# Rework of the second layer's tail (transpose, softmax denominator, division, ELU, output norm) interleaved with the next batch's first layer

A Trainium2 kernel in raw Bass, reviewed for correctness before it was run.

## The reference

~~~python
import numpy as np
import jax
import jax.numpy as jnp
def _softmax(x, axis=-1):
    return jax.nn.softmax(x, axis=axis)
def _gelu(x):
    return jax.nn.gelu(x, approximate=True)
def _silu(x):
    return jax.nn.silu(x)
def _sigmoid(x):
    return jax.nn.sigmoid(x)
def _layernorm(x, axis=-1, eps=1e-05):
    m = jnp.mean(x, axis=axis, keepdims=True)
    v = jnp.var(x, axis=axis, keepdims=True)
    return (x - m) / jnp.sqrt(v + eps)
def _scatter_add(tgt, idx, src, axis=0):
    return tgt.at[idx].add(src)
def _segment_sum(src, seg, n):
    return jax.ops.segment_sum(src, seg, n)
kernel_name = 'mk_adj_resnorm_d2_adj_r2_87d675'
def setup_inputs(seed: int=0):
    np.random.seed(seed)
    _w = jnp.asarray
    def _rec_inputs():
        import jax
        import jax.numpy as jnp
        _gk = jax.random.key(seed)
        x = -0.0005207 + 1.001 * jax.random.normal(jax.random.fold_in(_gk, 1), (8, 1024, 128), jnp.float32)
        _a = jax.random.bernoulli(jax.random.fold_in(_gk, 2), 0.0078125, (1024, 1024))
        _a = jnp.logical_or(_a, jnp.swapaxes(_a, -1, -2))
        _a = jnp.logical_or(_a, jnp.eye(1024, dtype=bool))
        adj = _a.astype(jnp.int32)
        return (x, adj)
    x, adj = _rec_inputs()
    def _L0_gnn_setup():
        import jax, jax.numpy as jnp
        import numpy as np
        import math
        CHUNK = 128
        NUM_HEADS = 4
        EPS = 1e-05
        key = jax.random.key(seed)
        ks = jax.random.split(key, 12)
        B, N, F = (4, 1024, 128)
        x = jax.random.normal(ks[0], (B, N, F), dtype=jnp.float32)
        adj_matrix = jax.random.randint(ks[1], (N, N), 0, 2, dtype=jnp.int32)
        s = 1.0 / math.sqrt(F)
        Wq = jax.random.normal(ks[2], (F, F), dtype=jnp.float32) * s
        bq = jnp.zeros((F,), dtype=jnp.float32)
        Wk = jax.random.normal(ks[3], (F, F), dtype=jnp.float32) * s
        bk = jnp.zeros((F,), dtype=jnp.float32)
        Wv = jax.random.normal(ks[4], (F, F), dtype=jnp.float32) * s
        bv = jnp.zeros((F,), dtype=jnp.float32)
        Wo = jax.random.normal(ks[5], (F, F), dtype=jnp.float32) * s
        bo = jnp.zeros((F,), dtype=jnp.float32)
        gamma = jnp.ones((F,), dtype=jnp.float32)
        beta = jnp.zeros((F,), dtype=jnp.float32)
        return {'x': x, 'adj_matrix': adj_matrix, 'Wq': Wq, 'bq': bq, 'Wk': Wk, 'bk': bk, 'Wv': Wv, 'bv': bv, 'Wo': Wo, 'bo': bo, 'gamma': gamma, 'beta': beta}
    _L0_gnn_all = _L0_gnn_setup()
    _L0_gnn_in = {k: v for k, v in _L0_gnn_all.items() if k in ('Wq', 'bq', 'Wk', 'bk', 'Wv', 'bv', 'Wo', 'bo', 'gamma', 'beta')}
    del _L0_gnn_all
    def _L1_gnn_setup():
        import jax, jax.numpy as jnp
        import numpy as np
        ALPHA = 0.2
        key = jax.random.key(seed)
        k1, k2, k3, k4 = jax.random.split(key, 4)
        B, N, Din, Dout = (8, 1024, 128, 128)
        h = jax.random.normal(k1, (B, N, Din), dtype=jnp.float32)
        adj = jax.random.randint(k2, (N, N), 0, 2, dtype=jnp.int32)
        w_bound = float(np.sqrt(6.0 / (Din + Dout)))
        a_bound = float(np.sqrt(6.0 / (2 * Dout + 1)))
        W = jax.random.uniform(k3, (Din, Dout), dtype=jnp.float32, minval=-w_bound, maxval=w_bound)
        a = jax.random.uniform(k4, (2 * Dout, 1), dtype=jnp.float32, minval=-a_bound, maxval=a_bound)
        return {'h': h, 'adj': adj, 'W': W, 'a': a}
    _L1_gnn_all = _L1_gnn_setup()
    _L1_gnn_in = {k: v for k, v in _L1_gnn_all.items() if k in ('W', 'a')}
    del _L1_gnn_all
    return {'x': x, 'adj': adj, 'L0_gnn_Wq': _L0_gnn_in['Wq'], 'L0_gnn_bq': _L0_gnn_in['bq'], 'L0_gnn_Wk': _L0_gnn_in['Wk'], 'L0_gnn_bk': _L0_gnn_in['bk'], 'L0_gnn_Wv': _L0_gnn_in['Wv'], 'L0_gnn_bv': _L0_gnn_in['bv'], 'L0_gnn_Wo': _L0_gnn_in['Wo'], 'L0_gnn_bo': _L0_gnn_in['bo'], 'L0_gnn_gamma': _L0_gnn_in['gamma'], 'L0_gnn_beta': _L0_gnn_in['beta'], 'L1_gnn_W': _L1_gnn_in['W'], 'L1_gnn_a': _L1_gnn_in['a']}
def reference(x, adj, L0_gnn_Wq, L0_gnn_bq, L0_gnn_Wk, L0_gnn_bk, L0_gnn_Wv, L0_gnn_bv, L0_gnn_Wo, L0_gnn_bo, L0_gnn_gamma, L0_gnn_beta, L1_gnn_W, L1_gnn_a):
    import jax
    import jax.numpy as jnp
    def _L0_gnn_ref(x, adj_matrix, Wq, bq, Wk, bk, Wv, bv, Wo, bo, gamma, beta):
        import jax, jax.numpy as jnp
        import numpy as np
        import math
        CHUNK = 128
        NUM_HEADS = 4
        EPS = 1e-05
        B, N, Fin = x.shape
        H = NUM_HEADS
        Dout = Wq.shape[0]
        Dh = Dout // H
        Nc = N // CHUNK
        q = (x @ Wq.T + bq).reshape(B, N, H, Dh).transpose(0, 2, 1, 3)
        k = (x @ Wk.T + bk).reshape(B, N, H, Dh).transpose(0, 2, 1, 3)
        v = (x @ Wv.T + bv).reshape(B, N, H, Dh).transpose(0, 2, 1, 3)
        kc = k.reshape(B, H, Nc, CHUNK, Dh)
        vc = v.reshape(B, H, Nc, CHUNK, Dh)
        scores = jnp.einsum('bhnd,bhjcd->bhnjc', q, kc) / jnp.sqrt(jnp.asarray(Dh, dtype=q.dtype))
        scores = jnp.clip(scores, -10.0, 10.0)
        mask = adj_matrix.reshape(N, Nc, CHUNK)[None, None]
        scores = jnp.where(mask == 0, jnp.asarray(-10.0, scores.dtype), scores)
        attn = jax.nn.softmax(scores, axis=-1)
        ctx = jnp.einsum('bhnjc,bhjcd->bhnd', attn, vc)
        ctx = ctx.transpose(0, 2, 1, 3).reshape(B, N, Dout)
        out = ctx @ Wo.T + bo
        out = out + x
        mu = jnp.mean(out, axis=-1, keepdims=True)
        var = jnp.mean(jnp.square(out - mu), axis=-1, keepdims=True)
        out = (out - mu) * jax.lax.rsqrt(var + EPS) * gamma + beta
        return out
    def _L1_gnn_ref(h, adj, W, a):
        import jax, jax.numpy as jnp
        import numpy as np
        ALPHA = 0.2
        Wh = jnp.matmul(h, W)
        D = W.shape[1]
        e_src = jnp.matmul(Wh, a[:D])
        e_dst = jnp.matmul(Wh, a[D:])
        e = e_src + jnp.swapaxes(e_dst, 1, 2)
        e = jnp.where(e > 0, e, ALPHA * e)
        mask = (adj > 0)[None, :, :]
        e = jnp.where(mask, e, -jnp.inf)
        alpha_w = jax.nn.softmax(e, axis=-1)
        h_prime = jnp.matmul(alpha_w, Wh)
        return jax.nn.elu(h_prime)
    x = _layernorm(x + _L0_gnn_ref(x, adj, L0_gnn_Wq, L0_gnn_bq, L0_gnn_Wk, L0_gnn_bk, L0_gnn_Wv, L0_gnn_bv, L0_gnn_Wo, L0_gnn_bo, L0_gnn_gamma, L0_gnn_beta), axis=-1)
    x = _layernorm(x + _L1_gnn_ref(x, adj, L1_gnn_W, L1_gnn_a), axis=-1)
    return x
_drawn_inputs = setup_inputs
def setup_inputs(seed=0):
    import zlib
    import numpy as np
    out = dict(_drawn_inputs(seed))
    spreads = {'L0_gnn_bq': (0.0, 0.389),
     'L0_gnn_bk': (0.0, 2.0),
     'L0_gnn_bv': (0.0, 0.1),
     'L0_gnn_bo': (0.0, 0.269),
     'L0_gnn_gamma': (1.0, 0.2),
     'L0_gnn_beta': (0.0, 0.1)}
    factors = {}
    for name, (base, spread) in spreads.items():
        noise = np.random.default_rng([zlib.crc32(name.encode()), seed]).standard_normal(out[name].shape)
        drawn = base * np.exp(spread * noise) if base else spread * noise
        out[name] = jnp.asarray(drawn.astype(out[name].dtype))
    for name, factor in factors.items():
        out[name] = (out[name] * factor).astype(out[name].dtype)
    return out
~~~

## The kernel before

This version passed the check below.

Parts that the change does not touch are left out, as marked.

~~~python
import math
from contextlib import ExitStack
import numpy as np
import concourse.bass as bass
from concourse import mybir
F32 = mybir.dt.float32
F32R = mybir.dt.float32r
BF16 = mybir.dt.bfloat16
U8 = mybir.dt.uint8
I32 = mybir.dt.int32
ALU = mybir.AluOpType
ACT = mybir.ActivationFunctionType
AX = mybir.AxisListType
P = 128
HEADS = 4
SCORE_CLIP = 10.0
NEG_SLOPE = 0.2
LN_EPS = 1e-5
TINY = 1e-30
NEG_BIG = -1e30
def build(nc, x, adj, Wq, bq, Wk, bk, Wv, bv, Wo, bo, gamma, beta, W1, a1, out):
    B, N, F = x.shape
    assert F == P and N % P == 0
    NT = N // P
    DH = F // HEADS
    HALF = 512
    NH = N // HALF
    Q = 4
    NQ = N // Q
    assert NT * Q == DH and NT == 8
    SCALE = 1.0 / math.sqrt(DH)
    LO = float(np.exp(np.float32(-SCORE_CLIP)))
    HI = float(np.exp(np.float32(SCORE_CLIP)))
    E_SLOTS = 3
    LAG = 2
    P_SLOTS = 2 * HEADS
    SEL_ROWS = NT * Q * P // N
    EARLY = 4
    CUT = 6
    GROUPS = ((0, 1), (2, 3), (4, 5), (6, 7))
    with ExitStack() as ctx:
        def sb(name, shape, dt=F32):
            return ctx.enter_context(nc.sbuf_tensor(name, shape, dt))
        def sem(name):
            return ctx.enter_context(nc.semaphore(name))
# ... lines 46 to 84 left out
        m_tmp = sb("m_tmp", [P, NT])
        den = sb("den", [P, NT])
        shift_col = m_tmp
        q_hi = u_sb[:, 0, :].bitcast(F32R)
# ... lines 89 to 104 left out
        h_exp = u_sb[:, 5, :]
        h1 = u_sb[:, 6, :]
        den_sb = u_sb[:, 7, :]
        z1 = u_sb[:, 7, :]
        out_sb = u_sb[:, 7, :]
        ps = [ctx.enter_context(nc.psum_tensor(f"ps{n}", [P, N], F32)) for n in range(2)]
        ps_u = ctx.enter_context(nc.psum_tensor("ps_u", [P, N], F32))
        ps_rest = ctx.enter_context(nc.psum_tensor("ps_rest", [P, N], F32))
# ... lines 113 to 118 left out
        b_loaded = sem("b_loaded")
        adj_loaded = [sem(f"adj_loaded{t}") for t in range(NT)]
        ident_ready = sem("ident_ready")
        memsets = sem("memsets")
        consts = sem("consts")
        sel_ready = sem("sel_ready")
        adj_cmp = sem("adj_cmp")
        adj_ps = sem("adj_ps")
        clip_made = sem("clip_made")
        keep_act = sem("keep_act")
        keep_dve = sem("keep_dve")
        wT_ps = sem("wT_ps")
        wT_ready = sem("wT_ready")
        wa_ps = sem("wa_ps")
        wa_ready = sem("wa_ready")
        bo_ready = sem("bo_ready")
        x_loaded = sem("x_loaded")
        xT_ps = sem("xT_ps")
        xT_ready = sem("xT_ready")
        q_ps = sem("q_ps")
        k_ps = sem("k_ps")
        v_ps = sem("v_ps")
        hi_ready = sem("hi_ready")
        lo_ready = sem("lo_ready")
        v_ready = sem("v_ready")
        q_stacked = sem("q_stacked")
        k_stacked = [sem(f"k_stacked{h}") for h in range(HEADS)]
        scores_ready = sem("scores_ready")
        exp_ready = sem("exp_ready")
        probs_ready = sem("probs_ready")
        u_ready = sem("u_ready")
        u_saved = sem("u_saved")
        sums_done = sem("sums_done")
        r_chain = sem("r_chain")
        r_split = sem("r_split")
        r_ps = sem("r_ps")
        u_scaled = sem("u_scaled")
        added = sem("added")
        o_ps = sem("o_ps")
        xb_ready = sem("xb_ready")
        var_ready = sem("var_ready")
        rstd_ready = sem("rstd_ready")
        act_chain = sem("act_chain")
        dve_chain = sem("dve_chain")
        shift_ready = sem("shift_ready")
        x1_ready = sem("x1_ready")
        x1_more = sem("x1_more")
        x1T_ps = sem("x1T_ps")
        x1T_ready = sem("x1T_ready")
        wh_ps = sem("wh_ps")
        drow_ps = sem("drow_ps")
        sd_ps = sem("sd_ps")
        wh_ready = sem("wh_ready")
        m_ready = sem("m_ready")
        mrow_ps = sem("mrow_ps")
        slope_ready = sem("slope_ready")
        shifted = sem("shifted")
        exp1_ready = sem("exp1_ready")
        probs1_ready = sem("probs1_ready")
        h_ps = sem("h_ps")
        hT_ready = sem("hT_ready")
        den_ready = sem("den_ready")
        den_ps = sem("den_ps")
        hp_ps = sem("hp_ps")
        den_inv = sem("den_inv")
        h1_ready = sem("h1_ready")
        elu_exp = sem("elu_exp")
        out_ready = sem("out_ready")
        out_stored = sem("out_stored")
        ADDS = sum(len(g) - 1 for g in GROUPS) + 1
        DVE_CHAIN = 22
        ACT_CHAIN = 4
        def adds_before(j):
            return sum(1 for g in GROUPS for c in g[1:] if c < j)
        TAIL_PE = {4: "turn", 6: "den"}
        TAIL_ACT = {3: "save", 7: "divide", 9: "elu", 19: "rstd"}
        TAIL_DVE = {3: "den", 6: "inverse", 9: "residual", 11: "elu", 13: "stats0", 15: "stats1",
                    17: "variance", 21: "out0", 23: "out1"}
        HELD = {6: (6,), 8: (7, 8, 9)}
        DVE_KEEPS = (0, 2, 4, 6)
        MAX_TILES = (range(0, 6), range(6, NT))
        block = ctx.enter_context(nc.Block())
        @block.sync
        def _(sp):
            sp.dma_start(x_sb[:], x[0].rearrange("(t p) f -> p t f", p=P)).then_inc(x_loaded, 16)
            for n, w in enumerate((Wq, Wk, Wv, Wo, W1)):
                sp.dma_start(w_nat[n], w).then_inc(w_loaded, 16)
            sp.dma_start(a_sb[:, 0:1], a1[0:P, :]).then_inc(b_loaded, 16)
            sp.dma_start(a_sb[:, 1:2], a1[P:2 * P, :]).then_inc(out_stored, 16)
            for t in range(NT):
                sp.dma_start(adj_i[t], adj[t * P:(t + 1) * P, :]).then_inc(adj_loaded[t], 16)
            def stack(i):
                def copies(st, src, quad, h, done):
                    sp.dma_start(st[quad * DH:(quad + 1) * DH, h, :].bitcast(F32),
                                 src[h * DH:(h + 1) * DH, :].bitcast(F32)).then_inc(done, 16)
                for src, quads, done in ((q_hi, (0, 2), hi_ready), (q_lo, (1, 3), lo_ready)):
                    sp.wait_ge(done, i * 2 + 1)
                    for quad in quads:
                        for h in range(HEADS):
                            copies(q_st, src, quad, h, q_stacked)
                sp.wait_ge(hi_ready, i * 2 + 2)
                sp.wait_ge(lo_ready, i * 2 + 2)
                for h in range(HEADS):
                    for quad in range(4):
                        copies(k_st, k_hi if quad < 2 else k_lo, quad, h, k_stacked[h])
            def batch(i, last):
                if not last:
                    sp.wait_ge(xb_ready, i * 2 + 2)
                    sp.dma_start(x_sb[:], x[bass.ds(i + 1, 1)].rearrange("a (t p) f -> p (a t) f", p=P)
                                 ).then_inc(x_loaded, 16)
                    stack(i + 1)
                sp.wait_ge(out_ready, i + 1)
                sp.dma_start(out[bass.ds(i, 1)].rearrange("a (t p) f -> p (a t) f", p=P),
                             out_sb.rearrange("p (t f) -> p t f", f=F)).then_inc(out_stored, 16)
            stack(0)
            with sp.Fori(0, B - 1) as i:
                batch(i, False)
            batch(B - 1, True)
            sp.wait_ge(out_stored, 16 * B + 16)
        @block.gpsimd
        def _(pool):
            pool.memset(ident[:], 0.0).then_inc(memsets, 1)
            pool.memset(ident_bf[:], 0.0).then_inc(memsets, 1)
            pool.wait_ge(memsets, 2)
            for m in (ident, ident_bf):
                pool.affine_select(out=m[:], in_=m[:], compare_op=ALU.not_equal, fill=1.0, base=0,
                                   pattern=[[-1, P]], channel_multiplier=1).then_inc(ident_ready, 1)
            pool.memset(eps_col[:], LN_EPS).then_inc(consts, 1)
            pool.memset(lo_col[:], LO).then_inc(consts, 1)
            pool.memset(ones32[:], 1.0).then_inc(consts, 1)
            pool.memset(quad_first[:], 0.0).then_inc(memsets, 1)
            pool.memset(one_hot[:], 0.0).then_inc(memsets, 1)
            pool.memset(sel_flat, 0.0).then_inc(memsets, 1)
            pool.wait_ge(memsets, 5)
            pool.memset(one_hot[:, DH - 1:DH], 1.0).then_inc(consts, 1)
            sel_v = sel_flat.rearrange("p a (k h d) -> p (a k) h d", h=HEADS, d=DH)
            pool.affine_select(out=sel_v, in_=sel_v, compare_op=ALU.not_equal, fill=1.0, base=0,
                               pattern=[[-1, NT * Q], [-DH, HEADS], [0, DH]], channel_multiplier=1
                               ).then_inc(consts, 1)
            for h in range(HEADS):
                pool.wait_ge(consts, 5 + h)
                pool.memset(quad_first[h * DH:h * DH + 1, :], 1.0).then_inc(consts, 1)
            pool.wait_ge(bo_ready, 1)
# ... lines 262 to 271 left out
        def _(act):
# ... lines 273 to 278 left out
            act.wait_ge(wT_ps, 1)
            act.activation(w_t[:, 0:4, :].rearrange("p a f -> p (a f)"), ps_u[:, 0:4 * F], ACT.Copy
                           ).then_inc(wT_ready, 1)
            act.activation(w_t[:, 4, :], ps_u[:, 4 * F:5 * F], ACT.Copy).then_inc(wT_ready, 1)
            def rstd_of(i, k, step):
                act.wait_ge(var_ready, i * 3 + k + 1)
# ... lines 285 to 288 left out
            def save_xT(i):
                act.wait_ge(xT_ps, i + 1)
                act.activation(xT[:], ps[0][:], ACT.Copy).then_inc(xT_ready, 1)
            def high_parts(i):
                act.wait_ge(q_ps, i + 1)
# ... lines 294 to 296 left out
            def save_v(i):
                act.wait_ge(v_ps, i + 1)
                act.activation(v_sb[:].rearrange("p t f -> p (t f)"), ps_u[:], ACT.Copy
                               ).then_inc(v_ready, 1)
            def first_layer(i, tail):
                def save_u(j, half):
                    act.wait_ge(u_ready, i * NT * NH + j * NH + half + 1)
                    if half == 0:
                        if j == 5 and tail:
                            act.wait_ge(out_ready, i)
                        elif j == NT - 1:
                            act.wait_ge(out_stored, i * 16 + 16)
                    act.activation(u_sb[:, j, half * HALF:(half + 1) * HALF],
                                   ps_u[:, half * HALF:(half + 1) * HALF], ACT.Copy).then_inc(u_saved, 1)
                for g in range(NT * HEADS):
                    act.wait_ge(scores_ready, i * NT * HEADS + g + 1)
                    if g >= E_SLOTS:
                        act.wait_ge(probs_ready, i * NT * HEADS + g - E_SLOTS + 1)
                    elif tail:
                        act.wait_ge(probs1_ready, i * NT - (NT - 1 - g) % E_SLOTS)
                    act.activation(e_sb[:, g % E_SLOTS, :], ps[g % 2][:], ACT.Exp, scale=SCALE
                                   ).then_inc(exp_ready, 1)
                    if tail and g in TAIL_ACT:
                        second_end(i - 1, TAIL_ACT[g])
                    j, half = divmod(g - 2 * HEADS - LAG + 1, HEADS)
                    if j >= 0 and half < NH:
                        save_u(j, half)
                saved = max(0, NT * HEADS - 2 * HEADS - LAG + 1)
                for j in range(NT):
                    for half in range(NH):
                        if j * HEADS + half >= saved:
                            save_u(j, half)
            def layers(i, last):
                if not last:
                    save_xT(i + 1)
                rstd_of(i, 0, 1)
                if not last:
                    high_parts(i + 1)
                    save_v(i + 1)
                rstd_of(i, 1, 2)
                act.wait_ge(shift_ready, i + 1)
                for t in range(NT // 2, NT):
                    ins = act.activation(x1[:, t, :], z0[:, t * P:(t + 1) * P], ACT.Identity,
                                         bias=shift_col[:, t:t + 1], scale=rstd_col[:, t:t + 1])
                ins.then_inc(x1_more, 1)
                for half in range(NH):
                    s = slice(half * HALF, (half + 1) * HALF)
                    act.wait_ge(x1T_ps, i * 2 + half + 1)
                    act.activation(x1T[:, s], ps_u[:, s], ACT.Copy).then_inc(x1T_ready, 1)
                act.wait_ge(wh_ps, i + 1)
                act.activation(wh, ps[1][:], ACT.Copy).then_inc(wh_ready, 1)
                def exp1(t):
                    act.wait_ge(shifted, i * NT + t + 1)
                    act.activation(e_sb[:, t % E_SLOTS, :], e_sb[:, t % E_SLOTS, :], ACT.Exp
                                   ).then_inc(exp1_ready, 1)
                for t in range(NT):
                    if t >= E_SLOTS:
                        act.wait_ge(probs1_ready, i * NT + t - E_SLOTS + 1)
                    for n, which in enumerate(((0, HALF), (HALF, N)) if t == 0 else ((0, N),)):
                        s = slice(*which)
                        if t == 0:
                            act.wait_ge(mrow_ps, i * 3 + n + 1)
                        ins = act.activation(e_sb[:, t % E_SLOTS, s], ps[0][:, s], ACT.Identity,
                                             bias=d_slope[:, t:t + 1])
                    ins.then_inc(slope_ready, 1)
                    if t:
                        exp1(t - 1)
                exp1(NT - 1)
            def second_end(i, step):
                if step == "save":
                    act.wait_ge(h_ps, i * 2 + 2)
                    act.activation(hT, ps_u[:], ACT.Copy).then_inc(hT_ready, 1)
                elif step == "divide":
                    act.wait_ge(hp_ps, i + 1)
                    act.wait_ge(den_inv, i + 1)
                    for t in range(NT):
                        ins = act.activation(h1[:, t * P:(t + 1) * P], ps_u[:, t * P:(t + 1) * P],
                                             ACT.Identity, scale=den[:, t:t + 1])
                    ins.then_inc(h1_ready, 1)
                elif step == "elu":
                    act.wait_ge(h1_ready, i + 1)
                    act.activation(h_exp, h1, ACT.Relu, scale=-1.0).then_inc(act_chain, 1)
                    act.wait_ge(act_chain, i * ACT_CHAIN + 3)
                    act.activation(h_exp, h_exp, ACT.Exp, scale=-1.0).then_inc(elu_exp, 1)
                elif step == "rstd":
                    rstd_of(i, 2, 4)
            save_xT(0)
            act.wait_ge(consts, 5 + HEADS)
            act.activation(sel[:].rearrange("p k m -> p (k m)"),
                           sel_flat.rearrange("p a c -> p (a c)"), ACT.Copy).then_inc(sel_ready, 1)
            act.wait_ge(b_loaded, 7 * 16)
            high_parts(0)
            save_v(0)
            act.wait_ge(sel_ready, 1)
            for t in range(NT):
                q = slice(t * P, (t + 1) * P)
                for m, dst, bias, scale in ((0, clip_t, lo_col[:], HI), (1, keep_t, 0.0, 255.0)):
                    if m and t in DVE_KEEPS:
                        continue
                    act.wait_ge(adj_ps, 2 * t + m + 1)
                    act.activation(dst[:, :, q], adj_t(m, t).rearrange("p (c q) -> p c q", q=P),
                                   ACT.Identity, bias=bias, scale=scale
                                   ).then_inc(keep_act if m else clip_made, 1)
            first_layer(0, False)
            with act.Fori(0, B - 1) as i:
                layers(i, False)
                first_layer(i + 1, True)
            layers(B - 1, True)
            for step in TAIL_ACT.values():
                second_end(B - 1, step)
        @block.tensor
        def _(pe):
            pe.wait_ge(ident_ready, 2)
            pe.wait_ge(w_loaded, 5 * 16)
            for n in range(5):
                mm = pe.transpose(ps_u[:, n * F:(n + 1) * F], w_nat[n], ident[:])
            mm.then_inc(wT_ps, 1)
            def turn_x(i):
                pe.wait_ge(x_loaded, i * 16 + 16)
                for t in range(NT):
                    mm = pe.transpose(ps[0][:, t * P:(t + 1) * P], x_sb[:, t, :], ident[:])
                mm.then_inc(xT_ps, 1)
            def queries_keys(i):
                if isinstance(i, int) and i == 0:
                    pe.wait_ge(wT_ready, 2)
                pe.wait_ge(xT_ready, i + 1)
                for n, (dst, done) in enumerate(((ps[1], q_ps), (ps[0], k_ps))):
                    for half in range(NH):
                        s = slice(half * HALF, (half + 1) * HALF)
                        mm = pe.matmul(dst[:, s], w_t[:, n, :], xT[:, s], start=True, stop=True)
                    mm.then_inc(done, 1)
            def values(i):
                for t in range(NT):
                    mm = pe.matmul(ps_u[:, t * P:(t + 1) * P], xT[:, t * P:(t + 1) * P], w_t[:, 2, :],
                                   start=True, stop=True)
                mm.then_inc(v_ps, 1)
            def scores(i, j, h, tail):
                g = j * HEADS + h
                if g == 0:
                    if tail:
                        pe.wait_ge(slope_ready, i * NT)
                    else:
                        pe.wait_ge(lo_ready, i * 2 + 2)
                    pe.wait_ge(q_stacked, i * 4 * HEADS * 16 + 4 * HEADS * 16)
                elif g == 1:
                    if tail:
                        pe.wait_ge(shifted, i * NT)
                else:
                    pe.wait_ge(exp_ready, i * NT * HEADS + g - 1)
                if j == 0:
                    pe.wait_ge(k_stacked[h], i * 4 * 16 + 4 * 16)
                for half in range(NH):
                    s = slice(half * HALF, (half + 1) * HALF)
                    mm = pe.matmul(ps[g % 2][:, s], k_st[:, h, j * P:(j + 1) * P], q_st[:, h, s],
                                   start=True, stop=True)
                mm.then_inc(scores_ready, 1)
            def first_layer(i, tail):
                def probs(j, h):
                    return p_sb[:, (j * HEADS + h) % P_SLOTS, :]
                def times_v(j, half):
                    if j:
                        pe.wait_ge(u_saved, i * NT * NH + (j - 1) * NH + half + 1)
                    elif half == 0:
                        pe.wait_ge(v_ready, i + 1)
                        if tail:
                            pe.wait_ge(h1_ready, i)
                    s = slice(half * HALF, (half + 1) * HALF)
                    for h in range(HEADS):
                        d = slice(h * DH, (h + 1) * DH)
                        mm = pe.matmul(ps_u[d, s], v_sb[:, j, d], probs(j, h)[:, s], start=True, stop=True)
                    mm.then_inc(u_ready, 1)
                def sums(j, quarters):
                    if quarters[0] == 0:
                        pe.wait_ge(probs_ready, i * NT * HEADS + (j + 1) * HEADS)
                    for c in quarters:
                        k = j * Q + c
                        for h in range(HEADS):
                            mm = pe.matmul(chunk_sums[j >= CUT][h * DH:(h + 1) * DH, :],
                                           one_hot[:, DH - 1 - k:2 * DH - 1 - k],
                                           probs(j, h)[:, c * NQ:(c + 1) * NQ],
                                           start=(k in (0, CUT * Q)), stop=(k in (CUT * Q - 1, NT * Q - 1)),
                                           skip_group_check=True)
                    if k in (CUT * Q - 1, NT * Q - 1):
                        mm.then_inc(sums_done, 1)
                for g in range(EARLY if tail else 0, NT * HEADS + HEADS + LAG, 2):
                    if g < NT * HEADS:
                        for n in (g, g + 1):
                            scores(i, n // HEADS, n % HEADS, tail)
                    if tail and g in TAIL_PE:
                        second_end(i - 1, TAIL_PE[g])
                    for n in (HELD.get(g) if tail and g in HELD else (g, g + 1)):
                        j, piece = divmod(n - HEADS - LAG, HEADS)
                        if j == NT - 1 and piece % 2 == 0:
                            if piece == 0:
                                pe.wait_ge(r_split, i * 2 + 1)
                                pe.wait_ge(exp_ready, (i + 1) * NT * HEADS)
                                for k in range(3):
                                    inverse_sums(i, k)
                            else:
                                inverse_sums(i, 3)
                        if j >= 0 and piece < 2:
                            sums(j, (2 * piece, 2 * piece + 1))
                        elif j >= 0:
                            times_v(j, piece - 2)
            def inverse_sums(i, j):
                if j == 0:
                    pe.wait_ge(sel_ready, 1)
                if j == CUT:
                    pe.wait_ge(r_split, i * 2 + 2)
                if j >= 2:
                    pe.wait_ge(u_scaled, i * NT + j - 1)
                for c in range(Q):
                    for n in range(2):
                        mm = pe.matmul(ps[j % 2][:, c * NQ:(c + 1) * NQ], sel[:, j * Q + c, :],
                                       r_part[:, int(j >= CUT), n, :], start=(n == 0), stop=(n == 1))
                mm.then_inc(r_ps, 1)
            def layers(i, last):
                def project(n, half):
                    j = GROUPS[n][-1]
                    final = n == len(GROUPS) - 1
                    if half == 0 and n == 0:
                        pe.wait_ge(u_saved, (i + 1) * NT * NH)
                    if half == 0 or final:
                        pe.wait_ge(added, i * ADDS + adds_before(j + 1) + (half if final else 0))
                    for t in range(half * NT // 2, (half + 1) * NT // 2):
                        mm = pe.matmul(ps_u[:, t * P:(t + 1) * P], parts[n][:, t * P:(t + 1) * P],
                                       w_t[:, 3, :], start=(n == 0 and t == half * NT // 2),
                                       stop=final, skip_group_check=True)
                    if final:
                        mm.then_inc(o_ps, 1)
                for j in range(4, NT):
# ... lines 528 to 540 left out
                for half in range(NH):
                    pe.wait_ge((x1_ready, x1_more)[half], i + 1)
                    for t in range(half * NT // 2, (half + 1) * NT // 2):
                        mm = pe.transpose(ps_u[:, t * P:(t + 1) * P], x1[:, t, :], ident[:])
                    mm.then_inc(x1T_ps, 1)
                pe.wait_ge(wa_ready, 1)
# ... lines 547 to 579 left out
                for t in range(NT):
# ... lines 581 to 583 left out
                    for half in range(NH):
                        s = slice(half * HALF, (half + 1) * HALF)
                        pe.matmul(ps_u[:, s], wh[:, t * P:(t + 1) * P], p_sb[:, t, s],
                                  start=(t == 0), stop=(t == NT - 1), skip_group_check=True)
                    if t == 3:
# ... lines 589 to 593 left out
            def second_end(i, step):
                if step == "den":
                    pe.wait_ge(den_ready, i * 2 + 2)
                    for t in range(NT):
                        mm = pe.matmul(ps_small[:, t:t + 1], den_sb[:, t * P:(t + 1) * P], quad_first[:],
                                       start=True, stop=True)
                    mm.then_inc(den_ps, 1)
                elif step == "turn":
                    pe.wait_ge(hT_ready, i + 1)
                    for t in range(NT):
                        mm = pe.transpose(ps_u[:, t * P:(t + 1) * P], hT[:, t * P:(t + 1) * P], ident[:])
                    mm.then_inc(hp_ps, 1)
            def turn_adj(t):
# ... lines 607 to 637 left out
            layers(B - 1, True)
            for step in TAIL_PE.values():
                second_end(B - 1, step)
        @block.vector
        def _(dve):
# ... lines 643 to 650 left out
            HALF_TILES = (range(0, NT // 2), range(NT // 2, NT))
            def invert(i, part):
                steps = [i * 6 + part * 3]
                def chain(ins):
                    steps[0] = steps[0] + 1
                    ins.then_inc(r_chain, 1)
                    dve.wait_ge(r_chain, steps[0])
                dve.wait_ge(sums_done, i * 2 + part + 1)
# ... lines 659 to 663 left out
            def first_layer(i, end):
                for g in range(NT * HEADS):
# ... lines 666 to 668 left out
                    if g % HEADS == 0:
                        if j >= 2:
                            dve.wait_ge(u_ready, i * NT * NH + (j - 1) * NH)
                        elif end:
                            dve.wait_ge(h_ps, i * 2 - 1 + j)
                    dve.wait_ge(exp_ready, i * NT * HEADS + g + 1)
                    dve.scalar_tensor_tensor(out=p_sb[:, g % P_SLOTS, :], in0=e_sb[:, g % E_SLOTS, :],
                                             scalar=LO, in1=clip_t[:, j, :], op0=ALU.max,
                                             op1=ALU.min).then_inc(probs_ready, 1)
                    if end and g in TAIL_DVE:
                        end(TAIL_DVE[g])
            def layers(i, last):
                steps = [0]
                def mark(ins):
                    steps[0] += 1
                    ins.then_inc(dve_chain, 1)
                    return steps[0]
                def need(step):
                    dve.wait_ge(dve_chain, i * DVE_CHAIN + step)
                def chain(ins):
                    need(mark(ins))
                def take_stats(src, which):
                    for t in which:
                        ins = dve.bn_stats(stats[:, t, :], src[:, t, :])
                    return ins
                def variance():
                    dve.tensor_tensor(halves[:, 0, :], stats[:, :, 1], stats[:, :, 4], ALU.add)
                    step = mark(dve.tensor_tensor(halves[:, 1, :], stats[:, :, 1], stats[:, :, 4],
# ... lines 697 to 704 left out
                def normalise(src, dst, which):
                    for t in which:
                        ins = dve.tensor_scalar(dst[:, t, :], src[:, t, :], mean[:, t:t + 1],
                                                rstd_col[:, t:t + 1], ALU.subtract, ALU.mult)
                    return ins
                starts = {g[0]: n for n, g in enumerate(GROUPS)}
                group_of = {j: n for n, g in enumerate(GROUPS) for j in g}
# ... lines 712 to 730 left out
                for half in range(NH):
                    s = slice(half * HALF, (half + 1) * HALF)
                    dve.wait_ge(o_ps, i * 2 + half + 1)
                    step = mark(dve.tensor_tensor(y0[:, s], ps_u[:, s], xb[:, s], ALU.add))
                    if half:
                        take_stats(tiles(y0), HALF_TILES[0])
# ... lines 737 to 740 left out
                chain(take_stats(tiles(y0), HALF_TILES[1]))
                variance()
                for t in range(NT):
                    ins = dve.scalar_tensor_tensor(out=tiles(g0)[:, t, :], in0=tiles(y0)[:, t, :],
                                                   scalar=mean[:, t:t + 1], in1=rows[:, 1, :],
                                                   op0=ALU.subtract, op1=ALU.mult)
                chain(ins)
                dve.wait_ge(rstd_ready, i * 3 + 1)
                done = []
                for which in HALF_TILES:
                    for t in which:
                        ins = dve.scalar_tensor_tensor(out=tiles(z0)[:, t, :], in0=tiles(g0)[:, t, :],
                                                       scalar=rstd_col[:, t:t + 1],
                                                       in1=tiles(x_beta)[:, t, :],
                                                       op0=ALU.mult, op1=ALU.add)
                    done.append(mark(ins))
                need(done[0])
                take_stats(tiles(z0), HALF_TILES[0])
                need(done[1])
                chain(take_stats(tiles(z0), HALF_TILES[1]))
                variance()
                dve.wait_ge(rstd_ready, i * 3 + 2)
                dve.scalar_tensor_tensor(out=shift_col[:], in0=mean[:], scalar=-1.0, in1=rstd_col[:],
# ... lines 764 to 769 left out
                for half, which in enumerate(MAX_TILES):
                    w = slice(which[0], which[-1] + 1)
                    for t in which:
                        ins = dve.tensor_tensor_reduce(p_sb[:, t, :], ps_rest[:], bias_n[:, t, :], 1.0,
                                                       NEG_BIG, ALU.add, ALU.max, row_max[:, t:t + 1])
                    if half == 0:
                        dve.wait_ge(sd_ps, i + 1)
                        ins = dve.tensor_copy(sd_col[:].rearrange("p t c -> p (t c)"), ps[0][:, 0:2 * NT])
                    chain(ins)
                    step = mark(dve.tensor_tensor(m_tmp[:, w], row_max[:, w], sd_col[:, w, 0], ALU.add))
                    dve.tensor_scalar(d_slope[:, w], sd_col[:, w, 1], NEG_SLOPE, None, ALU.mult)
# ... lines 781 to 801 left out
                def end(step):
                    if step == "den":
                        dve.wait_ge(h_ps, i * 2 + 2)
                        dve.tensor_copy(den_sb[:, 0:HALF], ps_sum).then_inc(den_ready, 1)
                        dve.tensor_copy(den_sb[:, HALF:N], ps_small).then_inc(den_ready, 1)
                    elif step == "inverse":
                        dve.wait_ge(den_ps, i + 1)
                        dve.reciprocal(den[:], ps_small[:, 0:NT]).then_inc(den_inv, 1)
                    elif step == "residual":
                        dve.wait_ge(h1_ready, i + 1)
                        left["z1"] = mark(dve.scalar_tensor_tensor(
                            out=tiles(z1), in0=tiles(h1), scalar=0.0, in1=x1[:], op0=ALU.max,
                            op1=ALU.add))
                    elif step == "elu":
                        need(left["z1"])
                        dve.wait_ge(elu_exp, i + 1)
                        left["h1"] = mark(dve.scalar_tensor_tensor(
                            out=h1, in0=h_exp, scalar=-1.0, in1=z1, op0=ALU.add, op1=ALU.add))
                    elif step == "stats0":
                        need(left["h1"])
                        take_stats(tiles(h1), HALF_TILES[0])
                    elif step == "stats1":
                        left["stats"] = mark(take_stats(tiles(h1), HALF_TILES[1]))
                    elif step == "variance":
                        need(left["stats"])
                        variance()
                    elif step == "out0":
                        dve.wait_ge(rstd_ready, i * 3 + 3)
                        normalise(tiles(h1), tiles(out_sb), HALF_TILES[0])
                    elif step == "out1":
                        normalise(tiles(h1), tiles(out_sb), HALF_TILES[1]).then_inc(out_ready, 1)
                        assert steps[0] == DVE_CHAIN, steps
                return end
# ... lines 835 to 860 left out
            end = layers(B - 1, True)
            for step in TAIL_DVE.values():
                end(step)
_INS = ["x", "adj", "L0_gnn_Wq", "L0_gnn_bq", "L0_gnn_Wk", "L0_gnn_bk", "L0_gnn_Wv", "L0_gnn_bv",
        "L0_gnn_Wo", "L0_gnn_bo", "L0_gnn_gamma", "L0_gnn_beta", "L1_gnn_W", "L1_gnn_a"]
def kernel(**inputs):
# ... lines 867 to 872 left out
    for name in _INS:
        a = _np.ascontiguousarray(inputs[name])
        arrays[f"in_{name}"] = a
        args.append(nc.dram_tensor(f"in_{name}", a.shape, _mybir.dt.from_np(a.dtype),
                                   kind="ExternalInput").ap())
    shape = tuple(inputs["x"].shape)
    args.append(nc.dram_tensor("out_dram", shape, _mybir.dt.from_np(_np.dtype("float32")),
# ... lines 880 to 884 left out
~~~

## The change

The second layer's tail used to hold `ps_u` until the softmax denominator had been inverted, because the division read its operand from PSUM. ACT now lifts the transposed result into `h1` with a plain copy, and PE may start the next batch's `times_v` as soon as `hp_saved` is raised. The division then runs in place in SBUF in two halves, and the denominator, inverse, ELU and normalisation steps move to later slots of the interleaved schedule. The aim is to take the denominator chain off the path that gates PE.

~~~diff
--- before.py
+++ after.py
@@ -180,8 +180,9 @@
         den_ready = sem("den_ready")
         den_ps = sem("den_ps")
         hp_ps = sem("hp_ps")
         den_inv = sem("den_inv")
+        hp_saved = sem("hp_saved")
         h1_ready = sem("h1_ready")
         elu_exp = sem("elu_exp")
         out_ready = sem("out_ready")
         out_stored = sem("out_stored")
@@ -189,12 +190,12 @@
         DVE_CHAIN = 22
         ACT_CHAIN = 4
         def adds_before(j):
             return sum(1 for g in GROUPS for c in g[1:] if c < j)
-        TAIL_PE = {4: "turn", 6: "den"}
-        TAIL_ACT = {3: "save", 7: "divide", 9: "elu", 19: "rstd"}
-        TAIL_DVE = {3: "den", 6: "inverse", 9: "residual", 11: "elu", 13: "stats0", 15: "stats1",
-                    17: "variance", 21: "out0", 23: "out1"}
+        TAIL_PE = {4: "turn", 10: "den"}
+        TAIL_ACT = {3: "save", 6: "lift", 11: "divide0", 12: "divide1", 13: "elu", 21: "rstd"}
+        TAIL_DVE = {3: "den", 10: "inverse", 13: "residual", 15: "elu", 17: "stats0", 18: "stats1",
+                    19: "variance", 23: "out0", 25: "out1"}
         HELD = {6: (6,), 8: (7, 8, 9)}
         DVE_KEEPS = (0, 2, 4, 6)
         MAX_TILES = (range(0, 6), range(6, NT))
         block = ctx.enter_context(nc.Block())
@@ -365,15 +366,21 @@
             def second_end(i, step):
                 if step == "save":
                     act.wait_ge(h_ps, i * 2 + 2)
                     act.activation(hT, ps_u[:], ACT.Copy).then_inc(hT_ready, 1)
-                elif step == "divide":
+                elif step == "lift":
                     act.wait_ge(hp_ps, i + 1)
-                    act.wait_ge(den_inv, i + 1)
-                    for t in range(NT):
-                        ins = act.activation(h1[:, t * P:(t + 1) * P], ps_u[:, t * P:(t + 1) * P],
+                    act.activation(h1, ps_u[:], ACT.Copy).then_inc(hp_saved, 1)
+                elif step in ("divide0", "divide1"):
+                    half = int(step == "divide1")
+                    if half == 0:
+                        act.wait_ge(hp_saved, i + 1)
+                        act.wait_ge(den_inv, i + 1)
+                    for t in range(half * NT // 2, (half + 1) * NT // 2):
+                        ins = act.activation(h1[:, t * P:(t + 1) * P], h1[:, t * P:(t + 1) * P],
                                              ACT.Identity, scale=den[:, t:t + 1])
-                    ins.then_inc(h1_ready, 1)
+                    if half:
+                        ins.then_inc(h1_ready, 1)
                 elif step == "elu":
                     act.wait_ge(h1_ready, i + 1)
                     act.activation(h_exp, h1, ACT.Relu, scale=-1.0).then_inc(act_chain, 1)
                     act.wait_ge(act_chain, i * ACT_CHAIN + 3)
@@ -458,9 +465,9 @@
                         pe.wait_ge(u_saved, i * NT * NH + (j - 1) * NH + half + 1)
                     elif half == 0:
                         pe.wait_ge(v_ready, i + 1)
                         if tail:
-                            pe.wait_ge(h1_ready, i)
+                            pe.wait_ge(hp_saved, i)
                     s = slice(half * HALF, (half + 1) * HALF)
                     for h in range(HEADS):
                         d = slice(h * DH, (h + 1) * DH)
                         mm = pe.matmul(ps_u[d, s], v_sb[:, j, d], probs(j, h)[:, s], start=True, stop=True)
~~~

## The check

The check is the build for the chip, then a run in the instruction-level simulator with its race detector on. The run must end, and the outputs must be finite and agree with the reference within bounds. The ways it can end:

A. it passes
B. a data race: two accesses to the same memory (SBUF, PSUM or DRAM) that nothing orders, a PSUM bank conflict among them
C. a semaphore race: a wait that different increments can meet, or an increment or clear that is not ordered with a wait and can change what the wait sees
D. deadlock or hang: instructions wait on each other for ever, whether the build finds the cycle, the simulator stops, or the run times out
E. NaN or inf turns up in an output or on the way
F. wrong values: finite, but they differ from the reference by more than the check allows
G. a read of memory that was never written or still holds another tile's data, or an access out of bounds
H. the build refuses the kernel: no space, an operand or instruction that the hardware rules do not allow, or a check of the builder such as low-precision accumulation
I. the chip stops the program with an error

## The review, before the run

**`ps_u`.** PE "turn" writes it after `hT_ready`, and ACT "lift" reads it after `hp_ps`. The next writer is `times_v(0, 0)`, at n=8, which now waits `hp_saved, i`. There is one increment per batch, and `first_layer(i + 1, True)` waits for i+1. This is safe.

**`h1` (`u_sb[:, 6]`).** Lift no longer waits `den_inv`, but `hp_ps` follows `hT_ready`, which follows `h_ps`. So every earlier DVE and PE use in the second layer is done. "divide0" waits `hp_saved` before reading `h1` in place. "divide1" is behind it on the same engine, and `h1_ready` still comes once per batch. The DVE residual and both ELU steps wait on `h1_ready` or `elu_exp`. The later overwrites by `save_u(6, 0)` and `save_u(6, 1)` come behind `save_u(5, 0)` (g=29) on ACT, which waits `out_ready`, raised at DVE g=25. This is safe.

**`den_sb`, `z1`.** Both are slot 7. The residual writes `z1` after "inverse" waited `den_ps`, so PE has finished reading `den_sb`. This is safe.

**Deadlock.**
- PE "den" at g=10 follows scores 10 and 11, which need `exp_ready` 10, meaning exps 0 to 9.
- ACT reaches "divide0" after exp 11 and waits `den_inv`. DVE gives it after prob 10, which needs exp 10 and `den_ps`.
- DVE prob 8 needs `u_ready` 2, from PE g=8, which needs the lift at ACT g=6.
- "rstd" at ACT g=21 needs the variance at DVE g=19.
- All keys of `TAIL_PE` are even and at least `EARLY`.

No cycle was found. `DVE_CHAIN` and `ACT_CHAIN` counts are unchanged, and the final drain runs the steps in dictionary order.

**`ps_rest`: the place to trust least.** `ps[0]`, `ps[1]`, `ps_u` and `ps_rest` take two banks each, so PSUM is full. DVE reads the second-layer denominators as two 512-column pieces, `ps_sum` and `ps_small`. At that moment `ps` holds new scores and `ps_u` holds the layer result, so the two pieces must be the two banks of `ps_rest`. For the same reason `chunk_sums` must also lie in `ps_rest`, most likely with `chunk_sums[0]` in the `ps_sum` bank. The definitions are among the lines left out, but the bank count leaves no other home.

The first-layer sums therefore overwrite what `dve.tensor_copy(den_sb[:, 0:HALF], ps_sum).then_inc(den_ready, 1)` reads.

Before the change, PE ran "den" at g=6, ahead of the n=6 piece. Its `pe.wait_ge(den_ready, i * 2 + 2)` therefore also held back `sums(0, (0, 1))`. With `TAIL_PE = {4: "turn", 10: "den"}` that wait comes after n=6 and n=7, and `HELD = {6: (6,), ...}` still issues n=6 at g=6.

The waits left before `sums(0, (0, 1))`, relative to the batch, are these:
- `probs_ready` ≥ 4. The fourth increment is prob g=3, and the DVE "den" copies are issued after that instruction (`TAIL_DVE` 3), so it does not cover them.
- `exp_ready` ≥ 6, from scores 7. Exp 5 waits only `probs_ready` ≥ 3, so it reaches only prob 2.
- `hT_ready`, at "turn". It descends from ACT and `h_ps`, not from the DVE copies.

The first wait that would cover the copies is one for the fifth prob, and exp 7 is the earliest to ask for it. PE has no dependence on exp 7 at g=6. So the PE write with `start=True` at k=0 and the DVE read of the same PSUM words have no order between them. With luck in timing the copies finish first, since exps 4 and 5 still have to run on ACT. A detector that follows semaphores should report the pair all the same. The first exposure is the first looped batch, B=8.

PE "den" writes `ps_small[:, 0:8]` at g=10. `chunk_sums[1]` starts only at j=6, after `probs_ready` 28, which is behind the inverse at DVE g=10. That part is safe if `chunk_sums[0]` is in the other bank. Otherwise the start flag would also clear a live accumulation.

**Numerics, shapes, build.** PSUM copy followed by an SBUF multiply by the reciprocal is the same arithmetic in fp32. One more semaphore is unlikely to exceed the 256 on the core, of which some are reserved. No new uninitialised read appears.

Chances: A 0.13, B 0.77, C 0.02, D 0.03, E 0.005, F 0.03, G 0.005, H 0.01, I 0.00.

Forecast: B

## The result

The version failed with a data race.

~~~text
PsumBankConflict: PSUM bank conflict (core 0): PE WRITE(ps_rest) and the earlier DVE READ(ps_rest) both use PSUM bank 6, partitions 0-31, and nothing orders them: the earlier instruction is DVE instruction #187 and engine PE is only synchronized with DVE instructions through #186. Two engines may not access one 2048-byte PSUM bank within the same 32-partition quadrant at the same time, reads included and whether or not their bytes overlap (here partitions 0-127 on DVE and 0-31 on PE): the bank is one single-ported RAM per partition and the hardware does not arbitrate. On trn2 the NEFF runs to completion and NRT reports TRAINIUM_NC_ERROR_TYPE_PSUM_COLLISION (NRT_EXEC_COMPLETED_WITH_ERR, code 1004), a colliding read can return corrupted data and a colliding Activation or DVE write is mostly dropped; measured for every pairing of a PE write, an Activation read or write and a DVE read or write in one block, clean across quadrants and across banks. Order the two with a semaphore wait, or put them on different banks. (neuron-cc's scheduler fences such pairs, in a pass concourse does not run; Tile serializes the accesses to each PSUM bank.)
Prior Instruction I-2758 : DVE TensorCopy wait:S[h_ps]>=R[DVE_tmp_2488] out=[dt.float32@u_sb_set+7168:[[8192, 128], [1, 512]]] in=[dt.float32@ps_rest_set:[[1024, 128], [1, 512]]]  update:S[den_ready]++1
Current Instruction I-1703 :  PE Matmult wait:S[probs_ready]>=R[PE_tmp_1678] out=[dt.float32@ps_rest_set:[[1024, 32], [1, 256]]] in=[dt.float32@p_sb_set:[[8192, 128], [1, 256]], dt.float32@one_hot_set+31:[[63, 128], [1, 32]]] start_tensor_calc=True stop_tensor_calc=False tile_size=(128, 32) tile_position=(0, 0) 
~~~

## The repair

A later version passed the same check. Against the failing version:

~~~diff
--- before.py
+++ after.py
@@ -467,18 +467,20 @@
                         pe.wait_ge(v_ready, i + 1)
                         if tail:
                             pe.wait_ge(hp_saved, i)
                     s = slice(half * HALF, (half + 1) * HALF)
                     for h in range(HEADS):
                         d = slice(h * DH, (h + 1) * DH)
                         mm = pe.matmul(ps_u[d, s], v_sb[:, j, d], probs(j, h)[:, s], start=True, stop=True)
                     mm.then_inc(u_ready, 1)
                 def sums(j, quarters):
+                    if quarters[0] == 0 and tail and j in (0, CUT):
+                        pe.wait_ge(*((den_ready, i * 2) if j == 0 else (den_inv, i)))
                     if quarters[0] == 0:
                         pe.wait_ge(probs_ready, i * NT * HEADS + (j + 1) * HEADS)
                     for c in quarters:
                         k = j * Q + c
                         for h in range(HEADS):
                             mm = pe.matmul(chunk_sums[j >= CUT][h * DH:(h + 1) * DH, :],
                                            one_hot[:, DH - 1 - k:2 * DH - 1 - k],
                                            probs(j, h)[:, c * NQ:(c + 1) * NQ],
                                            start=(k in (0, CUT * Q)), stop=(k in (CUT * Q - 1, NT * Q - 1)),
~~~

## Why

**The fault.** The cause is `TAIL_PE = {4: "turn", 10: "den"}`, which was `{4: "turn", 6: "den"}`. The step "den" begins with `pe.wait_ge(den_ready, i * 2 + 2)`. That wait served two purposes: PE's matmuls over `den_sb`, and everything PE issued after it. In PE's loop the tail step runs before the pieces of the same g. With "den" at g=6 the wait therefore stood ahead of n=6, which is `sums(0, (0, 1))` (n - HEADS - LAG = 0). With "den" at g=10 it stands after n=6, because `HELD` still issues n=6 at g=6.

**The pair in the message.**
- The DVE TensorCopy writes `u_sb_set+7168`, which is slot 7 × 1024, or `den_sb`. It writes 512 columns and updates `den_ready`. It is `dve.tensor_copy(den_sb[:, 0:HALF], ps_sum)`.
- The PE Matmult uses `one_hot_set+31`, so DH - 1 - k = 31 and k = 0. It has `start_tensor_calc=True` and writes partitions 0-31, so h = 0. It is the first matmul of `sums(0, (0, 1))`.
- Both begin at the start of `ps_rest`. The words overlap as well as the bank: DVE reads columns 0-511 and PE writes columns 0-255.

**Why nothing orders them.** The matmul's own wait is `probs_ready` for the first four probs. DVE issues prob g=3 and then, through `TAIL_DVE` 3, the copy. The tool says PE is synchronized with DVE "only … through #186" while the read is #187. By code order #186 is prob 3 and #187 the copy directly behind it.

PE's other waits by then do not reach further. Scores 7 ask `exp_ready` ≥ 6, and exp 5 asks `probs_ready` ≥ 3. "turn" asks `hT_ready`, which comes from ACT. In the run the read came first, but only by timing.

**The repair.** For j = 0 with `tail`, `sums` now waits `den_ready` ≥ `i * 2`. There are two increments per batch, and `first_layer` for batch i runs the tail of batch i-1, so the value is the old (i-1)*2+2. PE cannot start the new sums until both copies have completed. This restores the lost order and cures the race rather than silencing the check. It adds no cycle: the copies follow prob 3 and `h_ps`, both upstream of this point.

The other branch, `den_inv` ≥ `i` at j = CUT, guards the reciprocal's read of `ps_small` before the second set of sums. By the code it looks redundant. That piece already waits `probs_ready` for prob 27, and DVE issues the reciprocal after prob 10. The run with only the first branch is not shown, so its need is not settled.

The `hp_saved` copy, the two-part division and the shifted DVE and ACT slots do not touch this pair. The repair leaves them as they are, and that version passed.

**Not settled.** The definitions of `ps_sum`, `ps_small` and `chunk_sums` are left out. The message fixes `ps_sum` and the first sums at the start of `ps_rest`. Placing `ps_small` in its other bank is an inference.

## On a chip

Yes, it could do harm whenever the two instructions overlap: the Trainium skill's PSUM page says a PE write and a VectorE read in one bank and quadrant raise `PSUM_COLLISION`, end with status 1004, and can give the reader wrong data. By the code, a write landing ahead of the read would also put new sums in place of the old denominators. Whether the timing on a chip would bring them together is not shown.

## The review in hindsight

The review was right, and named the pair the tool reported. The deciding step was to treat the moved "den" step as a moved wait: "Its `pe.wait_ge(den_ready, i * 2 + 2)` therefore also held back `sums(0, (0, 1))`." It then listed the nearest waits still ahead of n=6 and showed that the fourth `probs_ready` increment comes one DVE instruction before the copy. The tool's "only synchronized with DVE instructions through #186" agrees with that count.

The placement in `ps_rest` was reasoned from the bank count, since the definitions are left out, and the message confirms it for `ps_sum` and the first sums. The review also read the `ps_small` side as already ordered, on the condition that `chunk_sums[0]` lies in the other bank. The repair adds a wait there, but no run shows that the wait was needed.

## What to carry to other kernels

When a step that begins with a wait is moved later in an engine's program, list everything between its old and new place. Any of those instructions may have relied on that wait without naming it.
A wait on a producer's count covers at most the instructions up to the one that raised it, so a read issued directly after that increment is not covered.
For PSUM, do this per bank and quadrant, and count reads by VectorE and ScalarE as well as writes.
